# A change to a kernel

A Trainium2 kernel in raw Bass. Each change is traced through the code before it is run; then its result is given, and at the end why.

## The kernel

This version passes the check below. Parts that the changes do not touch are left out, as marked.

~~~python
import concourse.bass as bass
from concourse import mybir
from contextlib import ExitStack
import math
import struct
F32 = mybir.dt.float32
F16 = mybir.dt.float16
BF16 = mybir.dt.bfloat16
I32 = mybir.dt.int32
ALU = mybir.AluOpType
ACT = mybir.ActivationFunctionType
AX = mybir.AxisListType
def wait(engine, semaphore, value):
    if not isinstance(value, int) or value > 0:
        engine.wait_ge(semaphore, value)
def flamingo_kernel(nc, x, ctx_in, mask, g_xattn, g_ffn,
                    wv0, wk0, wq0, wo0, bo0, gate_w, sh_gate, sh_up, sh_down, rt_gate, rt_up, rt_down,
                    wq1, bq1, wkv1, bkv1, wo1, bo1, w_gate, w_up, w_down, out):
    B, S, E = x.shape
    S2 = ctx_in.shape[1]
    H = 16
    D0 = E // H
    D1 = wq1.shape[0] // H
    KC = 12
    KP = S2 // KC
    ROWS = H * S
    NTOK = B * S
    TT = NTOK // 128
    HALF = NTOK // 2
    G = 4
    HG = H // G
    GC = HG * S
    T0 = 8
    R0 = 2 * S
    HALF_ROWS = ROWS // 2
# ... lines 36 to 45 stand in the diff
    INNER0 = sh_gate.shape[1]
    IC = INNER0 // 128
# ... lines 48 to 53 stand in the diff
    W_SCALE = 2.0 ** 8
    ROUND = 1.5 * 2.0 ** 23
    LAST = B // 2 - 1
    EARLY = (B - 2) * S // 128
    ctx = ExitStack()
    with ctx:
        def sb(name, shape, dt=F32):
            return ctx.enter_context(nc.sbuf_tensor(name, shape, dt))
        sems = {}
        def sem(name):
            if name not in sems:
                sems[name] = ctx.enter_context(nc.semaphore(name))
            return sems[name]
        ident = sb("ident", [128, 128])
        ident16 = sb("ident16", [128, 128], F16)
        ones_f = sb("ones_f", [128, 128])
# ... lines 70 to 79 stand in the diff
        x_norm = sb("x_norm", [128, TT, E])
# ... lines 81 to 84 left out
        block_t = sb("block_t", [128, NTOK])
# ... lines 86 to 89 left out
        gate_w_sb = sb("gate_w_sb", [128, NE])
        g_w = sb("g_w", [128, NE + 1, INNER0])
        u_w = sb("u_w", [128, NE + 1, INNER0])
# ... lines 93 to 117 left out
        e_row = [sb(f"e_row{p}", [128, S2]) for p in range(2)]
        neg_max = sb("neg_max", [128, T0])
        row_sum = sb("row_sum", [128, T0])
# ... lines 121 to 128 stand in the diff
            size = 1
            for n in shape[1:]:
                size *= n
            words = size if dt in (F32, I32) else (size + 1) // 2
            t = region[0:shape[0], at[0]:at[0] + words]
            at[0] += words
            assert at[0] <= REGION, at[0]
            if dt is not F32:
                t = t.bitcast(dt)
            if len(shape) > 2:
# ... lines 139 to 148 stand in the diff
        any_row = [carve([KP, S]) for _ in range(2)]
        u_raw = [carve([128, R0]) for _ in range(2)]
        inv_b = carve([128, R0])
# ... lines 152 to 168 stand in the diff
        w8 = carve([128, 3, D0])
        block_diag = carve([128, 3, E])
        wo0_sb = carve([128, E])
# ... lines 172 to 192 stand in the diff
                   g_w[:].rearrange("p e i -> p (e i)")[0:KP, 0:KC * E].bitcast(F16)
                   .rearrange("p (c n e) -> p c n e", c=KC, n=2)]
# ... lines 195 to 199 left out
        at[0] = before_p1
# ... lines 201 to 216 left out
        at[0] = 0
# ... lines 218 to 224 left out
        turned_rows = nc.dram_tensor("turned_rows", [B, 128, 2, KC, 128], F16, kind="Internal").ap()
        inverse_rows = nc.dram_tensor("inverse_rows", [2, ROWS], F32, kind="Internal").ap()
        bank = ctx.enter_context(nc.psum_tensor("bank", [128, 8, 512], F32))
        U_BANK = 7
        T_BANK = 6
        def score_banks1(par, t):
            first = 3 * ((t + par) % 2)
# ... lines 232 to 237 left out
        def pair_chunks(u, cols):
            return pair_flat(u)[0:KP, 0:UC * 128].rearrange("p (c n) -> p c n", n=128)[:, :, 0:cols]
        block = ctx.enter_context(nc.Block())
# ... lines 241 to 246 stand in the diff
            k, at_b, at_par = RING0.index(what) - 2, b, par
# ... lines 248 to 272 left out
        def wait_apart(engine, name, *waits):
            for semaphore, count in waits:
                wait(engine, semaphore, count)
            engine.sem_inc(sem(f"passed_{name}"), 1)
        def batches(engine, body):
            body(0, 0, True, False)
            body(1, 1, False, False)
            with engine.Fori(1, LAST) as i:
                body(i * 2, 0, False, False)
                body(i * 2 + 1, 1, False, False)
            body(B - 2, 0, False, False)
            body(B - 1, 1, False, True)
        def per_use(b, par, n):
            if isinstance(b, int):
                return ((b - par) // 2 + 1) * n
            return (b - par) * (n // 2) + n
# ... lines 289 to 302 left out
        def load(engine, name, pairs):
            for dst, src in pairs:
                few = src.shape[-1] * src.shape[0] <= 1024 or len(src.shape) == 2 and src.shape[1] <= 8
                engine.dma_start(dst, src, allow_slow_non_contiguous=few).then_inc(sem(name), 16)
        def sync_load_context(sp, b, par):
            wait_apart(sp, "sp", (sem("low0"), b - 1))
            wait_apart(sp, "sp", (sem("c_sum0"), b - 1))
# ... lines 310 to 328 stand in the diff
        def sync_turned_out(sp, b):
            wait_apart(sp, "sp", (sem("ct_done0_1"), b + 1))
            sp.dma_start(turned_rows[b], c_t0).then_inc(sem("turned_out0"), 16)
        def sync_turned_in(sp, b, par, n):
            if n == 0:
                wait_apart(sp, "sp", (sem("scores1"), (b - 1) * T1))
            sp.dma_start(c_t1[par][:, n], turned_rows[b, :, n]).then_inc(sem("turned_in1"), 16)
        def sync_keep(sp, b, par, third):
            if third == 0:
                wait_apart(sp, "sp", (sem("pv_done1"), 4 * (b - 1)))
            part = slice(4 * third, 4 * third + 4)
# ... lines 340 to 342 left out
        def sync_turn1(sp, b, par, t):
            grp = 0 if t < GROUPS1[1][0] else 1
            first = GROUPS1[grp][0]
            if t == first:
                wait_apart(sp, "sp", (sem("pv_done1"), 4 * (b - 1) + 2 * grp + 2))
            wait_apart(sp, "sp", (sem("low_done1"), b * T1 + t + 1))
# ... lines 349 to 353 left out
            wait_apart(sp, "sp", (sem("inverse_row1"), 2 * b + grp + 1))
# ... lines 355 to 358 left out
            wait_apart(sp, "sp", (sem("inverse_out1"), (2 * b + grp + 1) * 16))
            wait_apart(sp, "sp", (sem("u_scaled1"), 2 * b + grp))
# ... lines 361 to 364 left out
        def _(sp):
            load(sp, "in_x", [(x_tok[:], x.rearrange("b s e -> (b s) e").rearrange("(t p) e -> p t e", p=128))])
            for n, w in enumerate((wq0, wk0, wv0)):
# ... lines 368 to 410 stand in the diff
                bq = bq1.rearrange("(k two p) -> two p k", two=2, p=D1)
                bkv = bkv1.rearrange("(k two part d) -> two part d k", two=2, part=2, d=D1)
                sp.wait_ge(sem("const_0"), 10)
                load(sp, "in_w1", [(bq1_pad[0:64, :, 0], bq[0]), (bq1_pad[64:128, :, 1], bq[1]),
                                   (bo1_col[:], bo1.rearrange("(e o) -> e o", o=1))])
                for two in range(2):
                    load(sp, "in_bv", [(bv1_col[64 * two:64 * two + 64], bkv[two, 1])])
                load(sp, "in_wf", [(wg_sb[:, 0], w_gate.rearrange("(j p) h -> p j h", p=128)),
                                   (wg_sb[:, 1], w_up.rearrange("(j p) h -> p j h", p=128)),
                                   (wg_sb[:, 2], w_down.rearrange("h (j p) -> h j p", p=128))])
            sync_split_out(sp, 0)
            sync_turned_out(sp, 0)
# ... lines 423 to 438 stand in the diff
            load(sp, "in_down0", [
# ... lines 440 to 471 left out
        def pool_rstd(pool, number, tiles_before, tiles):
            a, z = tiles
            pool.wait_ge(sem("ln_var"), tiles_before + z - a)
            pool.tensor_scalar(rstd[:, a:z], mean_var[:, a:z, 1], EPS, None, ALU.add).then_inc(sem("ln_eps"), 1)
            pool.wait_ge(sem("ln_eps"), number + 1)
            pool.tensor_tensor(rstd[:, a:z], rstd[:, a:z], half_neg[:, a:z], ALU.pow).then_inc(sem("ln_rstd"), 1)
# ... lines 478 to 481 left out
        @block.gpsimd
        def _(pool):
            for m in (bq1_pad, ident, ident16, ident_b, expert_row, spread_w, row_of):
                pool.memset(m[:], 0.0).then_inc(sem("const_0"), 1)
            for m in (ones_f, head_of):
                pool.memset(m[:], 1.0).then_inc(sem("const_0"), 1)
            pool.memset(half_neg[:], -0.5).then_inc(sem("const_0"), 1)
            pool.wait_ge(sem("const_0"), 10)
            for m in (ident, ident16, ident_b):
                pool.affine_select(out=m[:], in_=m[:], compare_op=ALU.not_equal, fill=1.0, base=0,
                                   pattern=[[-1, 128]], channel_multiplier=1).then_inc(sem("const"), 1)
            pool.affine_select(out=head_of[:], in_=head_of[:], compare_op=ALU.is_ge, fill=0.0, base=0,
# ... lines 494 to 504 stand in the diff
            pool.memset(c_split0[:], 0.0).then_inc(sem("pad0"), 1)
# ... lines 506 to 512 stand in the diff
                pool.memset(c_sum[p][:], 0.0).then_inc(sem("pv_zero"), 1)
            pool.wait_ge(sem("pv_zero"), 4)
            for p in range(2):
                pool.memset(c_pv[p][:, :, :, 0:1], 1.0).then_inc(sem("pv_const"), 1)
                pool.memset(c_sum[p][:, :, 0:1], float(KC)).then_inc(sem("pv_const"), 1)
            def split0(b, par):
                wait_apart(pool, "pool", (sem(f"ctx_in0_{par}"), per_use(b, par, 16)), (sem("ct_turned0"), 2 * b),
                           (sem("split_out0"), 16 * b))
                source = c_in[par][:].rearrange("p c (g d) -> p c g d", g=G)
                high, low = c_split0[0:KP, :, 0], c_split0[0:KP, :, 1]
                pool.tensor_copy(high, source).then_inc(sem("high0"), 1)
# ... lines 524 to 535 stand in the diff
                pool.tensor_copy(c_pv[par][:, :, :, 1:17], c_in[par][:].rearrange("p c (j d) -> p c j d", d=16))\
                    .then_inc(sem("c_pv0"), 1)
            def context_sum0(b, par):
                pool.tensor_tensor(sum_6[:], c_in[par][:, 0:6, :], c_in[par][:, 6:12, :], ALU.add).then_inc(sem("sum_step0"), 1)
                pool.wait_ge(sem("sum_step0"), b * 3 + 1)
                pool.tensor_tensor(sum_3[:], sum_6[:, 0:3, :], sum_6[:, 3:6, :], ALU.add).then_inc(sem("sum_step0"), 1)
# ... lines 542 to 546 left out
            def divide0(b, par, h):
# ... lines 548 to 550 left out
                pool.tensor_tensor(u0[:, par, h, :], u_raw[h][:], inv_b[:], ALU.mult).then_inc(sem("u_done0"), 1)
            split0(0, 0)
            mask0(0, 0)
# ... lines 554 to 563 stand in the diff
                if not last:
                    context_pv0(b + 1, 1 - par)
# ... lines 566 to 575 stand in the diff
            def low_weights(third):
                part = slice(3 * third, 3 * third + 3)
                for n, (w, split) in enumerate(((g_w, g_split), (u_w, u_split))):
                    pool.wait_ge(sem("gu_high"), 2 * third + n + 1)
# ... lines 580 to 587 stand in the diff
                pool.wait_ge(sem("hot_mask"), r + 1)
# ... lines 589 to 607 left out
            pe.wait_ge(sem("ln_norm"), TT * (layer + 1))
            wait(pe, sem("const"), 1)
# ... lines 610 to 612 left out
        def pe_block_turn(pe, ready, tiles, where, name="block_ready"):
            pe.wait_ge(sem(name), ready)
            for t in tiles:
                pe.transpose(where(t), block_t[:, 128 * t:128 * (t + 1)], ident[:]).then_inc(sem("block_turned"), 1)
        def pe_norm_half(pe, tiles):
# ... lines 618 to 651 stand in the diff
                pe.wait_ge(sem("c_sum0"), b + 1)
                pe.wait_ge(sem("any_row0"), b + 1)
            pe.wait_ge(sem("exp0"), b * (2 * NP) + (NP * h + i + 1))
            for c in (2 * i, 2 * i + 1):
                for j in range(4):
                    pe.matmul(bank[32 * j:32 * j + 32, U_BANK, 0:R0], c_pv[par][:, c, 4 * h + j, :],
                              p0[:, c, R0 * j:R0 * (j + 1)], start=(c == 0), stop=False)
            if i == NP - 1:
                for j in range(4):
                    last = pe.matmul(bank[32 * j:32 * j + 32, U_BANK, 0:R0].rearrange("p (h s) -> p h s", s=S),
                                     c_sum[par][:, 4 * h + j, :], any_row[par][:].unsqueeze(1).broadcast_to((KP, 2, S)),
                                     start=False, stop=True)
                last.then_inc(sem("pv_done0"), 1)
# ... lines 665 to 674 left out
        def pe_prep0(pe, b, n, place):
            pe.wait_ge(sem("low0"), b + 1)
            if isinstance(b, int) and b == 0 and n == 0:
                pe.wait_ge(sem("const"), 3)
            into = place.rearrange("p a b -> p (a b)").bitcast(F16)
# ... lines 680 to 687 left out
        def pe_turn1(pe, b, par, t, u, after_proj=False):
# ... lines 689 to 742 left out
        def _(pe):
            pe.wait_ge(sem("diag"), 3)
            pe.matmul(bank[:, 2, 0:E], block_diag[:, 0, :], block_diag[:, 1, :], start=True, stop=True)\
                .then_inc(sem("w0_made"), 1)
            pe_norm_t(pe, 0)
            pe.wait_ge(sem("in_w0"), 32)
            pe.transpose(bank[:, 3, 0:E], wo0_sb[:], ident[:]).then_inc(sem("w0_made"), 1)
            pe.wait_ge(sem("ln_t"), 2)
            pe.wait_ge(sem("w0_place"), 6)
            for n in range(2 * H):
# ... lines 753 to 759 stand in the diff
                    pe.wait_ge(sem("w0_place"), 6 + 4)
# ... lines 761 to 764 left out
                    last.then_inc(sem("w0_made"), 1)
                if n == 12:
                    pe.wait_ge(sem("w0_sb"), 2)
                    for k in range(2):
# ... lines 769 to 780 stand in the diff
            pe_prep0(pe, 1, 1, pair(1))
            def layer0(b, par, first, last):
                for h in range(2):
                    before = (b, par, 0) if h == 1 else (b - 1, 1 - par, 1)
# ... lines 785 to 795 stand in the diff
                        if i == 1 and not first:
                            wait_ring0(pe, b, par, "spread", h)
# ... lines 798 to 815 stand in the diff
            pe_proj0(pe, B, ring0("spread", 1))
# ... lines 817 to 822 left out
            def heads4(two, k, n, lhs, rhs, name):
                rows = slice(64 * two, 64 * two + 64)
# ... lines 825 to 838 left out
            pe.wait_ge(sem("in_ffn0"), 16 * 5)
# ... lines 840 to 1033 left out
            act.wait_ge(sem("st0"), b * (2 * NP) + (NP * h + i + 1))
# ... lines 1035 to 1056 left out
        def act_high1(act, b, par, t, u):
            grp = 0 if t < GROUPS1[1][0] else 1
            at = t - GROUPS1[grp][0]
# ... lines 1060 to 1072 left out
                act.wait_ge(sem("turned_out0"), 16 * b)
# ... lines 1074 to 1076 left out
        def _(act):
            def load_table(function):
                act.activation(warm[:], ones_f[:, 0:1], function).then_inc(sem("warm"), 1)
# ... lines 1080 to 1082 left out
            act.activation(tanh_g[:], gates[:], ACT.Tanh).then_inc(sem("tanh_g"), 1)
# ... lines 1084 to 1094 stand in the diff
            load_table(ACT.Exp)
            def layer0(b, par, first, last):
                for h in range(2):
                    for i in range(NP):
                        if i == NP - 1 and (h == 1 or not first):
                            act_u0(act, *((b, par, 0) if h == 1 else (b - 1, 1 - par, 1)))
                        act_exp0(act, b, par, h, i)
                        if h == 1 and i in (1, 3) and not (isinstance(b, int) and b + 2 >= B):
                            act_context0(act, b + 2, par, i // 2, ring0("prep", i // 2))
                        if h == 0 and i == 1 and par == 1 and not (isinstance(b, int) and b < 3):
                            act_block0(act, b - 1, ring0("spread", 0))
# ... lines 1106 to 1109 left out
            def gu_high(third):
                part = slice(3 * third, 3 * third + 3)
                for w, split in ((g_w, g_split), (u_w, u_split)):
                    act.copy(split[:, part, 0, :], w[:, part, :]).then_inc(sem("gu_high"), 1)
            act.wait_ge(sem("gu_scaled"), 2)
            act.wait_ge(sem("st0"), B * 2 * NP)
# ... lines 1116 to 1270 left out
        def dve_norm(dve, number, tiles):
            dve.wait_ge(sem("ln_rstd"), number + 1)
            for t in tiles:
                dve.tensor_scalar(x_norm[:, t, :], x_tok[:, t, :], mean_var[:, t, 0:1], rstd[:, t:t + 1],
                                  ALU.subtract, ALU.mult).then_inc(sem("ln_norm"), 1)
        def dve_residual(dve, turned, gate, tiles, where):
            dve.wait_ge(sem("block_turned"), turned)
            for t in tiles:
# ... lines 1279 to 1295 stand in the diff
                dve.tensor_copy(any_row[par][:], place[0:KP, 1, 0:S]).then_inc(sem("any_row0"), 1)
        def dve_inv0(dve, b, h, place):
            dve.wait_ge(sem("spread0"), b * 2 + (h + 1))
            if not (isinstance(b, int) and b == 0 and h == 0):
                dve.wait_ge(sem("u_done0"), b * 2 + h)
            dve.reciprocal(inv_b[:], place[:, 0, 0:R0]).then_inc(sem("inv0"), 1)
# ... lines 1302 to 1325 left out
        def dve_low1(dve, b, par, t):
# ... lines 1327 to 1331 left out
            dve.tensor_tensor(half[:, 1, :, 0:KP], e_row[(t + par) % 2][:].rearrange("p (c k) -> p c k", c=KC),
                              half[:, 0, :, 0:KP], ALU.subtract).then_inc(sem("low_done1"), 1)
        @block.vector
# ... lines 1335 to 1345 stand in the diff
                dve.tensor_tensor(block_diag[:, n, :].rearrange("p (h d) -> p h d", d=D0),
                                  w8[:, n, :].unsqueeze(1).broadcast_to((128, H, D0)),
# ... lines 1348 to 1355 stand in the diff
                                    bank[:, 2, 0:E].rearrange("p (g o d) -> p g o d", o=2, d=D0)[:, :, o, :])\
# ... lines 1357 to 1361 left out
                    .then_inc(sem("w0_place"), 1)
# ... lines 1363 to 1370 stand in the diff
            dve.wait_ge(sem("const_set"), 3)
# ... lines 1372 to 1392 stand in the diff
# ... lines 1393 to 1497 left out
                    dve.memset(half[:, n, :, KP:128], 0.0).then_inc(sem("const_set"), 1)
            dve.memset(lift[:], LIFT).then_inc(sem("const_set"), 1)
            dve.wait_ge(sem("const_set"), 8)
# ... lines 1501 to 1520 left out
                dve.wait_ge(sem("ln_norm"), 3 * TT + z)
# ... lines 1522 to 1596 left out
~~~

## The check

Each version is built for the chip and then run in the instruction-level simulator with its race detector on. The run must end, and the outputs must be finite and agree with the reference within bounds. A version can fail by a data race, a semaphore race, a deadlock, NaN or inf, wrong values, a read of memory that it has not written, or a refusal by the build. The simulator fills memory that was never written with NaN and refuses most reads of bytes that still belong to an earlier tile. The race detector takes semaphore waits and drains, with what follows from them, as order. Queue order serves between TensorE's matmuls and transposes, except in the row-tile case below; on another engine it does not order a compute instruction's write after an earlier compute instruction's read, whatever the distance. It also counts as data races, when nothing orders them, two engines on one PSUM bank and 32-partition quadrant, reads included; two matmuls from different row tiles of one tiling mode into one bank and quadrant; and two Pool instructions in which different Q7 cores both read or both write the same 16 partitions, the cores being counted from each operand's start partition. A wait on an engine's compute instruction covers its earlier compute instructions. Most reads of SBUF or PSUM bytes last written under another tensor's name are refused, padding included.

## Change 1, to the kernel above

~~~diff
--- before.py
+++ after.py
@@ -36,10 +36,10 @@
     NP = KC // 2
     FOLD = 64.0
     FOLD_MAX = 60000.0
-    MASKED = 1e9
-    MASK_ROW = 60000.0
+    MASKED = 1e19
+    RT = 64 + S
+    KS = 33 + 2 * D0
     HP = H // 2
-    KS = 33 + 2 * D0 + S
     T1 = ROWS // 128
     UC = KC // 2
     NE = gate_w.shape[1]
@@ -48,6 +48,7 @@
     INNER1 = w_gate.shape[0]
     JC = INNER1 // 128
     EPS = 1e-5
+    NEG = -1e20
     SCALE0 = float(E) ** -0.5
     SCALE1 = float(D1) ** -0.5
     LIFT = 14.0 * math.log(2.0)
@@ -70,10 +71,11 @@
         half_neg = sb("half_neg", [128, TT])
         head_of = sb("head_of", [128, H])
         inverse_row = sb("inverse_row", [4, 128])
-        row_of = sb("row_of", [S, HP, S], F16)
-        negc = sb("negc", [R0, 4], F16)
+        row_of = sb("row_of", [RT, H // 2, S], BF16)
+        negc = sb("negc", [RT, 4], F16)
         unfold = sb("unfold", [128, 4])
-        none_valid = sb("none_valid", [R0, 1], F16)
+        none_valid = sb("none_valid", [RT, 1], F16)
+        part_max = sb("part_max", [128, T0, 2])
         expert_id = sb("expert_id", [128, NE])
         expert_row = sb("expert_row", [NE, NE, 128], F16)
         x_tok = sb("x_tok", [128, TT, E])
@@ -121,8 +123,9 @@
         row_inv = sb("row_inv", [128, 2, T1])
         neg_shift = sb("neg_shift", [128, T1])
         lift = sb("lift", [128, 1])
-        mask_in = e_row[1][0:S].bitcast(I32)
-        REGION = 35080
+        masked = e_row[0][0:RT, :]
+        mask_in = e_row[1][0:RT].bitcast(I32)
+        REGION = 35072
         region = sb("region", [128, REGION])
         at = [0]
         def carve(shape, dt=F32):
@@ -139,10 +142,14 @@
                 dims = [f"d{n}" for n in range(len(shape) - 1)]
                 t = t.rearrange(f"p ({' '.join(dims)}) -> p {' '.join(dims)}", **dict(zip(dims, shape[1:])))
             return t
-        q0_flat = carve([KS, B * ROWS + 128 - R0], F16)
-        q0 = q0_flat[:, 0:B * ROWS].rearrange("q (b r) -> q b r", b=B)
-        c_stack = [carve([KS, HP, KC, 128], F16) for _ in range(2)]
-        hole_at = at[0]
+        q0 = carve([64 + KS, B, HP // 2, 2, 64], F16)
+        c_stack = [carve([64 + KS, HP // 2, KC, 128], F16) for _ in range(2)]
+        scores_end = at[0]
+        wo1_sb = carve([128, 8, 128])
+        wq1_sb = carve([128, 8, 128])
+        wk1_sb = carve([128, 8, 128])
+        wv1_sb = carve([128, 8, 128])
+        assert at[0] <= B * ROWS
         u0 = carve([128, 2, 2, R0])
         out0_w = carve([128, 4, 128])
         c_sum = [carve([KP, 8, 32]) for _ in range(2)]
@@ -152,17 +159,17 @@
         sum_3 = carve([KP, 3, E])
         sum_1 = carve([KP, E])
         split_at = B * ROWS + H * 128
-        c_split0, c_t0 = (w[:].rearrange("p e i -> p (e i)")[:, 0:KC * 128].bitcast(F16) for w in (g_w, u_w))
-        c_split0 = c_split0.rearrange("p (c n g d) -> p c n g d", c=KC, n=2, g=G)
-        c_t0 = c_t0.rearrange("p (n c k) -> p n c k", n=2, c=KC)
+        c_split0 = carve([128, KC, 2, G, 32], F16)
+        c_t0 = carve([128, 2, KC, 128], F16)
+        mask_flat = [carve([RT, S2 + 4], BF16) for _ in range(2)]
+        mask_bias = [m[:, 0:S2].rearrange("q (c k) -> q c k", c=KC) for m in mask_flat]
         before_p0 = at[0]
         p0 = carve([KP, KC, HALF_ROWS])
         after_p0 = at[0]
         c_pv = [carve([KP, KC, 8, 32]) for _ in range(2)]
         sum_6 = carve([KP, 6, E])
         spread_w = carve([128, 4, 32])
-        mask_rows = [carve([S, KC, 128], F16), e_row[0][0:S].bitcast(F16)[:, 0:KC * 128]
-                     .rearrange("p (c k) -> p c k", c=KC)]
+        q_now = [carve([64 + KS, HP // 2, 2, 64], F16) for _ in range(2)]
         at[0] = before_p0
         a_heads = carve([128, HP, 2, 64])
         v_heads = carve([128, 4, 128])
@@ -172,21 +179,15 @@
         wo0_t = carve([128, E])
         assert at[0] <= after_p0
         at[0] = 0
-        wo1_sb = carve([128, 8, 128])
-        wq1_sb = carve([128, 8, 128])
-        wk1_sb = carve([128, 8, 128])
-        wv1_sb = carve([128, 8, 128])
         wo1_t = carve([128, 8, 128])
-        queries_dead = at[0]
         d_w = carve([128, NE + 1, IC, 128])
         g_split = carve([128, NE + 1, 2, INNER0], F16)
         u_split = carve([128, NE + 1, 2, INNER0], F16)
-        scores_dead = at[0]
         d_split = carve([128, NE + 1, 2, IC, 128], F16)
+        assert at[0] <= scores_end
         at[0] = 0
         q1 = carve([128, 2, B, ROWS], F16)
         out1_w = carve([128, H, 128])
-        assert queries_dead <= (B - 3) * ROWS // 2 and scores_dead <= hole_at
         assert at[0] == split_at
         carve([128, KC, 2, E], F16)
         c_keep1 = [carve([128, KC, 2, E], F16)[0:KP],
@@ -241,6 +242,7 @@
         RING0 = [("s", 0, 0), ("s", 0, 1), ("spread", 0), ("s", 0, 2), ("s", 0, 3), ("s", 0, 4), ("s", 0, 5), ("neg", 0),
                  ("s", 1, 0), ("s", 1, 1), ("prep", 0), ("spread", 1), ("s", 1, 2), ("s", 1, 3), ("prep", 1),
                  ("s", 1, 4), ("s", 1, 5), ("neg", 1)]
+        ROWS_AT = (0, 1, 3, 4)
         def ring0(*what):
             return pair(RING0.index(what))
         def wait_ring0(pe, b, par, *what):
@@ -310,19 +312,21 @@
             sp.dma_start(c_in[par][:], ctx_in[b].rearrange("(p c) e -> p c e", c=KC)).then_inc(sem(f"ctx_in0_{par}"), 16)
         def sync_load_mask(sp, b):
             wait_apart(sp, "sp", (sem("mask_done"), b))
-            sp.dma_start(mask_in, mask[b, 0]).then_inc(sem("mask_in"), 16)
+            for at in (0, 64):
+                sp.dma_start(mask_in[at:at + S], mask[b, 0]).then_inc(sem("mask_in"), 16)
         def sync_stack(sp, b, par):
             wait_apart(sp, "sp", (sem("st0"), (b - 1) * (2 * NP)))
             wait_apart(sp, "sp", (sem("turned_out0"), 16 * (b + 1)))
-            wait_apart(sp, "sp", (sem("mask_done"), b + 1))
+            turned = turned_rows[b].rearrange("(g p) n c k -> p n g (c k)", p=2 * D0)
             for half in range(2):
-                pairs = slice(4 * half, 4 * half + 4)
-                turned = turned_rows[b].rearrange("(g p) n c k -> p n g (c k)", p=2 * D0)
                 for at, n in ((0, 0), (2 * D0, 1), (33, 0)):
-                    sp.dma_start(c_stack[par][at:at + 2 * D0, pairs].rearrange("p g c k -> p g (c k)"), turned[:, n, pairs])\
-                        .then_inc(sem(f"stack{par}_{half}"), 16)
-                sp.dma_start(c_stack[par][KS - S:KS, pairs], mask_rows[par].unsqueeze(1).broadcast_to((S, 4, KC, 128)))\
-                    .then_inc(sem(f"stack{par}_{half}"), 16)
+                    sp.dma_start(c_stack[par][64 * half + at:64 * half + at + 2 * D0].rearrange("p g c k -> p g (c k)"),
+                                 turned[:, n, 4 * half:4 * half + 4]).then_inc(sem(f"stack{par}_{half}"), 16)
+                if isinstance(b, int) and b == 0:
+                    sp.wait_ge(sem("q0_low"), 2 * H)
+                low = slice(64 * half, 64 * half + KS)
+                sp.dma_start(q_now[par][low].rearrange("p g o s -> p (g o s)"),
+                             q0[low, b].rearrange("p g o s -> p (g o s)")).then_inc(sem(f"stack{par}_{half}"), 16)
         def sync_split_out(sp, b):
             wait_apart(sp, "sp", (sem("low0"), b + 1))
             sp.dma_start(split_rows[b], c_split0[0:KP].rearrange("p c n g d -> p c n (g d)")).then_inc(sem("split_out0"), 16)
@@ -368,43 +372,37 @@
                 sp.dma_start(w8[:, n, :], w.unsqueeze(0).broadcast_to((H, D0, D0))).then_inc(sem("in_w8"), 16)
             load(sp, "in_w0", [(wo0_sb[:], wo0), (bo0_col[:], bo0.rearrange("(e o) -> e o", o=1))])
             sync_load_context(sp, 0, 0)
+            sp.wait_ge(sem("mask_gap"), 1)
             sync_load_mask(sp, 0)
             sync_load_context(sp, 1, 1)
             sp.wait_ge(sem("const_set"), 1)
             for p in range(2):
-                sp.dma_start(c_stack[p][32:33].rearrange("p g c k -> p g (c k)"),
-                             block_t[0:1, 0:KC * 64].bitcast(F16).unsqueeze(1).broadcast_to((1, HP, KC * 128)))\
-                    .then_inc(sem("stack_const"), 16)
-            sp.wait_ge(sem("const"), 6)
-            sp.dma_start(q0_flat[KS - S:KS, 0:B * ROWS].rearrange("q (n r) -> q n r", r=HALF_ROWS),
-                         row_of[:].rearrange("p h s -> p (h s)").unsqueeze(1).broadcast_to((S, 2 * B, HALF_ROWS)))\
-                .then_inc(sem("stack_const"), 16)
+                for at in (32, 96):
+                    sp.dma_start(c_stack[p][at:at + 1].rearrange("p g c k -> p g (c k)"),
+                                 block_t[0:1, 0:KC * 64].bitcast(F16).unsqueeze(1).broadcast_to((1, HP // 2, KC * 128)))\
+                        .then_inc(sem("stack_const"), 16)
             def layer0(b, par, first, last):
-                ahead = B - b if isinstance(b, int) else B
-                if ahead > 1:
-                    sync_stack(sp, b + 1, 1 - par)
-                if ahead > 3:
-                    sync_load_mask(sp, b + 3)
-                if ahead > 2:
-                    sync_split_out(sp, b + 2)
-                    sync_turned_out(sp, b + 2)
-                if ahead > 3:
-                    sync_load_context(sp, b + 3, 1 - par)
-                if ahead == 2:
-                    sp.wait_ge(sem("split_out0"), 16 * B)
-                    sp.wait_ge(sem("turned_out0"), 16 * B)
-                    load(sp, "in_ffn0", [(gate_w_sb[:], gate_w)])
-                    load_ffn0(g_w, rt_gate, sh_gate)
-                    load_ffn0(u_w, rt_up, sh_up)
-                    sp.wait_ge(sem("st0"), (B - 3) * 2 * NP)
+                if last:
                     load(sp, "in_w1", [(wo1_sb[:], wo1.rearrange("e (k p) -> e k p", p=128)),
                                        (wq1_sb[:], wq1.rearrange("(k p) e -> p k e", p=128))])
                     kv = wkv1.rearrange("(k two part d) e -> two part d k e", two=2, part=2, d=D1)
                     for two in range(2):
                         load(sp, "in_w1", [(wk1_sb[64 * two:64 * two + 64], kv[two, 0]),
                                            (wv1_sb[64 * two:64 * two + 64], kv[two, 1])])
-                if ahead == 1:
-                    load_small()
+                else:
+                    sync_stack(sp, b + 1, 1 - par)
+                    if not (isinstance(b, int) and b + 2 >= B):
+                        sync_load_context(sp, b + 2, par)
+                        sync_load_mask(sp, b + 2)
+                        sync_split_out(sp, b + 2)
+                        sync_turned_out(sp, b + 2)
+                    if first:
+                        load(sp, "in_ffn0", [(gate_w_sb[:], gate_w)])
+                        load_ffn0(g_w, rt_gate, sh_gate)
+                    elif isinstance(b, int) and b == 1:
+                        load_ffn0(u_w, rt_up, sh_up)
+                    elif isinstance(b, int):
+                        load_small()
             def load_ffn0(w, routed, shared):
                 load(sp, "in_ffn0", [(w[:, 0:NE, :], routed.rearrange("e h i -> h e i")), (w[:, NE, :], shared)])
             def load_small():
@@ -423,16 +421,8 @@
             sync_stack(sp, 0, 0)
             sync_load_mask(sp, 1)
             sync_split_out(sp, 1)
-            sync_load_context(sp, 2, 0)
-            sync_load_mask(sp, 2)
             sync_turned_out(sp, 1)
-            layer0(0, 0, True, False)
-            layer0(1, 1, False, False)
-            with sp.Fori(1, LAST - 1) as i:
-                layer0(i * 2, 0, False, False)
-                layer0(i * 2 + 1, 1, False, False)
-            for b in range(B - 4, B):
-                layer0(b, b % 2, False, b == B - 1)
+            batches(sp, layer0)
             sp.wait_ge(sem("split_out0"), 16 * B)
             sp.wait_ge(sem("turned_out0"), 16 * B)
             sp.wait_ge(sem("st0"), B * 2 * NP)
@@ -494,11 +484,13 @@
                                pattern=[[-D0, H]], channel_multiplier=1).then_inc(sem("const"), 1)
             pool.affine_select(out=spread_w[:], in_=spread_w[:], compare_op=ALU.not_equal, fill=1.0, base=0,
                                pattern=[[-32, 4], [0, 32]], channel_multiplier=1).then_inc(sem("const"), 1)
-            pool.affine_select(out=row_of[:], in_=row_of[:], compare_op=ALU.not_equal, fill=MASK_ROW, base=0,
-                               pattern=[[0, HP], [-1, S]], channel_multiplier=1).then_inc(sem("const"), 1)
+            pool.affine_select(out=row_of[:], in_=row_of[:], compare_op=ALU.not_equal, fill=1.0, base=0,
+                               pattern=[[0, H // 2], [-1, S]], channel_multiplier=1).then_inc(sem("const"), 1)
             pool.wait_ge(sem("const"), 6)
             pool.affine_select(out=head_of[:], in_=head_of[:], compare_op=ALU.is_ge, fill=0.0, base=D0 - 1,
                                pattern=[[D0, H]], channel_multiplier=-1).then_inc(sem("const"), 1)
+            pool.affine_select(out=row_of[:], in_=row_of[:], compare_op=ALU.not_equal, fill=1.0, base=-64,
+                               pattern=[[0, H // 2], [-1, S]], channel_multiplier=1).then_inc(sem("const"), 1)
             pool.affine_select(out=expert_row[:], in_=expert_row[:], compare_op=ALU.not_equal, fill=1.0, base=0,
                                pattern=[[-1, NE], [0, 128]], channel_multiplier=1).then_inc(sem("const"), 1)
             pool_rstd(pool, 0, 0, (0, TT))
@@ -506,7 +498,7 @@
             for e in range(NE):
                 pool.memset(expert_id[:, e:e + 1], float(e - NE)).then_inc(sem("const"), 1)
             for p in range(2):
-                pool.memset(mask_rows[p], 0.0).then_inc(sem("pad0"), 1)
+                pool.memset(mask_flat[p][:, S2:S2 + 4], 0.0).then_inc(sem("pad0"), 1)
             pool.wait_ge(sem("pad0"), 3)
             for p in range(2):
                 pool.memset(c_pv[p][:], 0.0).then_inc(sem("pv_zero"), 1)
@@ -524,12 +516,10 @@
                 pool.wait_ge(sem("high0"), b + 1)
                 pool.tensor_tensor(low, source, high, ALU.subtract).then_inc(sem("low0"), 1)
             def mask0(b, par):
-                wait_apart(pool, "pool", (sem("mask_in"), 16 * (b + 1)))
-                if not (isinstance(b, int) and b < 2):
-                    for half in range(2):
-                        wait_apart(pool, "pool", (sem(f"stack{par}_{half}"), per_use(b - 2, par, 64)))
-                pool.tensor_scalar(mask_rows[par][:, :, 0:KP], mask_in.rearrange("q (p c) -> q c p", c=KC),
-                                   0.0, -MASK_ROW, ALU.is_equal, ALU.mult).then_inc(sem("mask_done"), 1)
+                wait_apart(pool, "pool", (sem("mask_in"), (b + 1) * 32), (sem("part_max0"), 2 * T0 * (b - 1)),
+                           (sem("st0"), (b - 1) * (2 * NP)))
+                pool.tensor_scalar(mask_bias[par][:], mask_in.rearrange("q (p c) -> q c p", c=KC),
+                                   0.0, NEG, ALU.is_equal, ALU.mult).then_inc(sem("mask_done"), 1)
             def context_pv0(b, par):
                 wait_apart(pool, "pool", (sem(f"ctx_in0_{par}"), per_use(b, par, 16)), (sem("pv_done0"), 2 * (b - 1)),
                            (sem("pv_const"), 4))
@@ -554,10 +544,10 @@
             split0(1, 1)
             context_pv0(0, 0)
             context_sum0(0, 0)
-            mask0(1, 1)
             def layer0(b, par, first, last):
+                if not last:
+                    mask0(b + 1, 1 - par)
                 if not (isinstance(b, int) and b + 2 >= B):
-                    mask0(b + 2, par)
                     split0(b + 2, par)
                 if not first:
                     divide0(b - 1, 1 - par, 0)
@@ -566,10 +556,10 @@
                     context_sum0(b + 1, 1 - par)
                 if not first:
                     divide0(b - 1, 1 - par, 1)
-                if last:
+                if isinstance(b, int) and b >= B - 2:
                     pool.wait_ge(sem("in_ffn0"), 16 * 5)
-                    for w in (g_w, u_w):
-                        pool.tensor_scalar(w[:], w[:], W_SCALE, None, ALU.mult).then_inc(sem("gu_scaled"), 1)
+                    w = (g_w, u_w)[b - (B - 2)]
+                    pool.tensor_scalar(w[:], w[:], W_SCALE, None, ALU.mult).then_inc(sem("gu_scaled"), 1)
             batches(pool, layer0)
             divide0(B - 1, 1, 0)
             divide0(B - 1, 1, 1)
@@ -580,8 +570,9 @@
                     pool.tensor_tensor(split[:, part, 1, :], w[:, part, :], split[:, part, 0, :], ALU.subtract)\
                         .then_inc(sem("gu_low"), 1)
             low_weights(0)
+            pool_rstd(pool, 1, TT, (0, TT))
+            pool.wait_ge(sem("ln_norm"), 2 * TT)
             low_weights(1)
-            pool_rstd(pool, 1, TT, (0, TT))
             low_weights(2)
             def expert_tokens(r):
                 a, z = FFN_HALVES[r // NE]
@@ -618,34 +609,52 @@
             pe.wait_ge(sem("ln_norm"), TT * 2 + tiles[-1] + 1)
             for t in tiles:
                 pe.transpose(in_bank_7(t), x_norm[:, t, :], ident[:]).then_inc(sem("ln_turned"), 1)
-        def pe_rows0(pe, b, par, t):
-            if t % 4 == 0:
+        def pe_rows0(pe, b, par, t, k):
+            low = 64 * (t // 4)
+            if t % 4 == 0 and k == 0:
                 pe.wait_ge(sem(f"stack{par}_{t // 4}"), per_use(b, par, 64))
-            wait(pe, sem("max_done0"), b * T0 + t)
-            for k in range(3):
-                last = pe.matmul(bank[:, k, 0:4 * KP], q0_flat[0:KS, bass.ds(b * ROWS + R0 * t, 128)],
-                                 c_stack[par][0:KS, t, 4 * k:4 * k + 4, 0:KP], start=True, stop=True)
-            last.then_inc(sem("scores0"), 1)
+            if k != 1:
+                wait(pe, sem("part_max0"), 2 * (b * T0 + t - 1) + (1 if k == 0 else 2))
+            last = pe.matmul(bank[:, k, 0:4 * KP], q_now[par][low:low + KS, t % 4].rearrange("p o s -> p (o s)"),
+                             c_stack[par][low:low + KS, t % 4, 4 * k:4 * k + 4, 0:KP], start=True, stop=True)
+            if k != 0:
+                last.then_inc(sem("scores0"), 1)
         def pe_neg0(pe, b, par, h, place):
             pe.wait_ge(sem("negc0"), b * 2 + (h + 1))
             for t in range(4):
-                last = pe.matmul(place[:, 0, R0 * t:R0 * (t + 1)], negc[:, t:t + 1].broadcast_to((R0, 128)), ident16[0:R0, 0:R0],
-                                 start=True, stop=True)
+                last = pe.matmul(place[:, 0, R0 * t:R0 * (t + 1)].rearrange("p (o s) -> p o s", o=2),
+                                 negc[:, t:t + 1].broadcast_to((RT, 128)),
+                                 ident16[0:RT, :].rearrange("p (o s) -> p o s", o=2)[:, :, 0:S], start=True, stop=True)
             if h == 0:
-                last = pe.matmul(place[:, 1, 0:S], none_valid[:].broadcast_to((R0, 128)), ident16[0:R0, 0:S],
+                last = pe.matmul(place[:, 1, 0:S], none_valid[:].broadcast_to((RT, 128)), ident16[0:RT, 0:S],
                                  start=True, stop=True)
             last.then_inc(sem("neg_turned0"), 1)
-        def pe_st0(pe, b, par, h, i):
+        def pe_st0(pe, b, par, h, i, rows=None):
             wait_ring0(pe, b, par, "s", h, i)
             if i == 0:
                 pe.wait_ge(sem("neg_row0"), b * 2 + (h + 1))
-            for n in range(2):
+                pe.wait_ge(sem("mask_done"), b + 1)
+            low = 64 * h
+            into = ring0("s", h, i)
+            def masks(n):
                 c = 2 * i + n
-                for g in range(4):
-                    rows = HALF_ROWS * h + R0 * g
-                    last = pe.matmul(ring0("s", h, i)[:, n, R0 * g:R0 * (g + 1)], c_stack[par][0:KS, 4 * h + g, c, :],
-                                     q0[0:KS, b, rows:rows + R0], start=True, stop=True)
-            last.then_inc(sem("st0"), 1)
+                pe.matmul(into[:, n, 0:HALF_ROWS], mask_flat[par][low:low + S, KP * c:KP * c + 128],
+                          row_of[low:low + S].rearrange("p h s -> p (h s)"), start=True, stop=False)
+            def scores(n, pairs):
+                for g in pairs:
+                    last = pe.matmul(into[:, n, R0 * g:R0 * (g + 1)].rearrange("p (o s) -> p o s", o=2),
+                                     c_stack[par][low:low + KS, g, 2 * i + n, :], q_now[par][low:low + KS, g, :, 0:S],
+                                     start=False, stop=(g == 3))
+                return last
+            def beside(k):
+                if rows is not None:
+                    pe_rows0(pe, *rows, k)
+            masks(0)
+            scores(0, range(4))
+            masks(1)
+            scores(1, range(4)).then_inc(sem("st0"), 1)
+            for k in range(3):
+                beside(k)
         def pe_pv0(pe, b, par, h, i):
             if i == 0:
                 wait(pe, sem("u_raw0"), b * 2 + h)
@@ -753,7 +762,8 @@
                 h, half = n // 2, n % 2
                 if n >= 3:
                     pe.wait_ge(sem("q0_low"), n - 2)
-                pe.matmul(bank[0:64, n % 3, 0:HALF], a_heads[:, h // 2, h % 2],
+                low = 64 * (h // 8)
+                pe.matmul(bank[low:low + 64, n % 3, 0:HALF], a_heads[:, h // 2, h % 2],
                           x_norm_t[:, HALF * half:HALF * (half + 1)], start=True, stop=True)\
                     .then_inc(sem("q0_made"), 1)
                 if n == 8:
@@ -769,12 +779,12 @@
                         pe_prep0(pe, 0, k, pair(k))
             pe.wait_ge(sem("q0_low"), 2 * H)
             pe.wait_ge(sem("const_set"), 3)
-            pe.wait_ge(sem("stack_const"), 48)
+            pe.wait_ge(sem("stack_const"), 64)
             for t in range(4):
-                pe_rows0(pe, 0, 0, t)
+                for k in range(3):
+                    pe_rows0(pe, 0, 0, t, k)
             pe.wait_ge(sem("ct_done0_0"), 1)
             pe_neg0(pe, 0, 0, 0, pair(0))
-            pe_rows0(pe, 0, 0, 4)
             pe.wait_ge(sem("any_row0"), 1)
             pe_prep0(pe, 1, 0, pair(0))
             pe.wait_ge(sem("ct_done0_1"), 1)
@@ -785,11 +795,12 @@
                     after = (b, par, 1) if h == 0 else (b + 1, 1 - par, 0)
                     has_before, has_after = h == 1 or not first, h == 0 or not last
                     for i in range(NP):
-                        if has_before:
+                        if has_before and i >= 2:
                             pe_pv0(pe, *before, i)
-                        if i in (1, 4) and has_after:
-                            pe_rows0(pe, after[0], after[1], 4 * after[2] + (1 if i == 1 else 3))
-                        pe_st0(pe, b, par, h, i)
+                        rows = None
+                        if i in ROWS_AT and has_after:
+                            rows = (after[0], after[1], 4 * after[2] + ROWS_AT.index(i))
+                        pe_st0(pe, b, par, h, i, rows)
                         if i in (1, 3) and h == 1 and not (isinstance(b, int) and b + 2 >= B):
                             wait_ring0(pe, b, par, "prep", i // 2)
                             pe_prep0(pe, b + 2, i // 2, ring0("prep", i // 2))
@@ -798,18 +809,15 @@
                             pe_spread0(pe, b - 1, h, ring0("spread", h))
                             if h == 0 and par == 1 and not (isinstance(b, int) and b < 3):
                                 pe_proj0(pe, b - 1, ring0("spread", h))
-                        if i == 2:
-                            if has_after:
-                                pe_rows0(pe, after[0], after[1], 4 * after[2] + 2)
+                    pe_pv0(pe, b, par, h, 0)
                     if has_after:
                         wait_ring0(pe, b, par, "neg", h)
                         pe_neg0(pe, *after, ring0("neg", h))
-                    if not last:
-                        pe_rows0(pe, b + 1, 1 - par, 4 * h)
+                    pe_pv0(pe, b, par, h, 1)
             batches(pe, layer0)
             wait_ring0(pe, B, 0, "spread", 0)
             pe_spread0(pe, B - 1, 0, ring0("spread", 0))
-            for i in range(NP):
+            for i in range(2, NP):
                 pe_pv0(pe, B - 1, 1, 1, i)
             pe.wait_ge(sem("exp0"), B * 2 * NP)
             pe_spread0(pe, B - 1, 1, ring0("spread", 1))
@@ -1084,11 +1092,13 @@
             act_norm_t(act, 0)
             act.wait_ge(sem("w0_made"), 2)
             act.copy(wo0_t[:], bank[:, 3, 0:E]).then_inc(sem("w0_sb"), 1)
+            act.wait_ge(sem("const_set"), 2)
             for n in range(2 * H):
                 h, half = n // 2, n % 2
                 act.wait_ge(sem("q0_made"), n + 1)
-                act.copy(q0[0:33 + 2 * D0, 8 * half:8 * half + 8, S * h:S * (h + 1)],
-                         bank[0:33 + 2 * D0, n % 3, 0:HALF].rearrange("p (b s) -> p b s", s=S)).then_inc(sem("q0_high"), 1)
+                low, g = 64 * (h // 8), h % 8 // 2
+                act.copy(q0[low:low + KS, 8 * half:8 * half + 8, g, h % 2, 0:S],
+                         bank[low:low + KS, n % 3, 0:HALF].rearrange("p (b s) -> p b s", s=S)).then_inc(sem("q0_high"), 1)
                 if n == 10:
                     act.wait_ge(sem("w0_made"), 3)
                     act.copy(out0_w[:].rearrange("p a e -> p (a e)"), bank[:, 4, :]).then_inc(sem("w0_sb"), 1)
@@ -1279,17 +1289,28 @@
                 dve.scalar_tensor_tensor(x_tok[:, t, :], where(t), tanh_g[:, gate:gate + 1], x_tok[:, t, :],
                                          ALU.mult, ALU.add).then_inc(sem("residual"), 1)
         def dve_max0(dve, b, par, t):
-            dve.wait_ge(sem("scores0"), b * T0 + t + 1)
-            dve.tensor_reduce(neg_max[0:R0, t:t + 1], bank[0:R0, 0:3, 0:4 * KP], AX.XY, ALU.max, negate=True)\
+            if t == 0:
+                dve.wait_ge(sem("mask_done"), b + 1)
+            for part, (a, z) in enumerate(((0, 2), (2, 3))):
+                wait_apart(dve, "dve", (sem("scores0"), 2 * (b * T0 + t) + (part + 1)))
+                dve.tensor_tensor_reduce(out=masked[:, 4 * KP * a:4 * KP * z].rearrange("p (a k) -> p a k", a=z - a),
+                                         in0=bank[0:RT, a:z, 0:4 * KP],
+                                         in1=mask_bias[par][:, 4 * a:4 * z].rearrange("p (a c) k -> p a (c k)", a=z - a),
+                                         scale=-1.0, scalar=3.0e38, op0=ALU.add, op1=ALU.min,
+                                         accum_out=part_max[0:RT, t, part:part + 1]).then_inc(sem("part_max0"), 1)
+        def dve_neg0(dve, b, par, h, place):
+            dve.wait_ge(sem("part_max0"), 2 * (b * T0 + (4 * h + 4)))
+            tiles = slice(4 * h, 4 * h + 4)
+            dve.tensor_tensor(neg_max[0:RT, tiles], part_max[0:RT, tiles, 0], part_max[0:RT, tiles, 1], ALU.min)\
                 .then_inc(sem("max_done0"), 1)
-        def dve_neg0(dve, b, par, h, place):
-            dve.wait_ge(sem("max_done0"), b * T0 + (4 * h + 4))
+            dve.wait_ge(sem("max_done0"), b * 2 + (h + 1))
             if h == 0:
-                dve.scalar_tensor_tensor(none_valid[:], neg_max[0:R0, 0:1], MASKED, ones_f[0:R0, 0:1], ALU.is_ge, ALU.mult)
-            dve.scalar_tensor_tensor(negc[:], neg_max[0:R0, 4 * h:4 * h + 4], FOLD_MAX * FOLD, unfold[0:R0, :], ALU.min, ALU.mult)\
+                dve.scalar_tensor_tensor(none_valid[:], neg_max[0:RT, 0:1], MASKED, ones_f[0:RT, 0:1], ALU.is_ge, ALU.mult)
+            dve.scalar_tensor_tensor(negc[:], neg_max[0:RT, tiles], FOLD_MAX * FOLD, unfold[0:RT, :], ALU.min, ALU.mult)\
                 .then_inc(sem("negc0"), 1)
             dve.wait_ge(sem("neg_turned0"), b * 2 + (h + 1))
-            dve.tensor_copy(q0[32:33, b, HALF_ROWS * h:HALF_ROWS * (h + 1)], place[32:33, 0, 0:HALF_ROWS])\
+            row = slice(64 * h + 32, 64 * h + 33)
+            dve.tensor_copy(q_now[par][row, :, :, 0:S], place[row, 0, 0:HALF_ROWS].rearrange("p (g o s) -> p g o s", g=4, o=2))\
                 .then_inc(sem("neg_row0"), 1)
             if h == 0:
                 wait(dve, sem("pv_done0"), (b - 1) * 2)
@@ -1335,11 +1356,12 @@
         def _(dve):
             fold_twice = struct.unpack("<f", struct.pack("<I", 0x54005400))[0]
             dve.memset(block_t[0:1, 0:KC * 64], fold_twice).then_inc(sem("const_set"), 1)
-            dve.memset(q0_flat[:, B * ROWS:], 0.0).then_inc(sem("const_set"), 1)
+            dve.memset(e_row[1][32:64], 0.0).then_inc(sem("mask_gap"), 1)
+            dve.memset(q0.rearrange("p b g o s -> p (b g o s)").bitcast(F32), 0.0).then_inc(sem("const_set"), 1)
             dve.memset(unfold[:], 1.0 / FOLD).then_inc(sem("const_set"), 1)
             dve_stats(dve, 0, range(TT))
             dve.wait_ge(sem("in_w8"), 16 * 3)
-            dve.wait_ge(sem("const"), 8)
+            dve.wait_ge(sem("const"), 9)
             dve.memset(a_heads[:], 0.0).then_inc(sem("v_const"), 1)
             dve.memset(v_heads[:], 0.0).then_inc(sem("v_const"), 1)
             for n in range(3):
@@ -1348,8 +1370,8 @@
                                   head_of[:].unsqueeze(2).broadcast_to((128, H, D0)), ALU.mult).then_inc(sem("diag"), 1)
             dve_norm(dve, 0, range(TT))
             dve.wait_ge(sem("diag"), 3)
+            dve.wait_ge(sem("w0_made"), 1)
             dve.wait_ge(sem("v_const"), 2)
-            dve.wait_ge(sem("w0_made"), 1)
             for at in (0, 2 * D0, 33):
                 for o in range(2):
                     dve.tensor_copy(a_heads[:, :, o, at + D0 * o:at + D0 * (o + 1)],
@@ -1363,8 +1385,9 @@
             for n in range(2 * H):
                 h, half = n // 2, n % 2
                 dve.wait_ge(sem("q0_high"), n + 1)
-                low = q0[32:33 + 2 * D0, 8 * half:8 * half + 8, S * h:S * (h + 1)]
-                dve.tensor_tensor(low, bank[32:33 + 2 * D0, n % 3, 0:HALF].rearrange("p (b s) -> p b s", s=S), low,
+                at, g = 64 * (h // 8), h % 8 // 2
+                low = q0[at + 32:at + KS, 8 * half:8 * half + 8, g, h % 2, 0:S]
+                dve.tensor_tensor(low, bank[at + 32:at + KS, n % 3, 0:HALF].rearrange("p (b s) -> p b s", s=S), low,
                                   ALU.subtract).then_inc(sem("q0_low"), 1)
                 if n == 12:
                     dve_context(dve, (0, 1))
@@ -1372,21 +1395,17 @@
             for t in range(4):
                 dve_max0(dve, 0, 0, t)
             dve_neg0(dve, 0, 0, 0, pair(0))
-            dve_max0(dve, 0, 0, 4)
             def layer0(b, par, first, last):
                 for h in range(2):
                     after = (b, par, 1) if h == 0 else (b + 1, 1 - par, 0)
                     has_after = h == 0 or not last
+                    for t in range(4):
+                        if has_after:
+                            dve_max0(dve, after[0], after[1], 4 * after[2] + t)
+                        if t == 1 and not first:
+                            dve_inv0(dve, b - 1, h, ring0("spread", h))
                     if has_after:
-                        dve_max0(dve, after[0], after[1], 4 * after[2] + 1)
-                    if not first:
-                        dve_inv0(dve, b - 1, h, ring0("spread", h))
-                    if has_after:
-                        for t in (2, 3):
-                            dve_max0(dve, after[0], after[1], 4 * after[2] + t)
                         dve_neg0(dve, *after, ring0("neg", h))
-                    if not last:
-                        dve_max0(dve, b + 1, 1 - par, 4 * h)
             batches(dve, layer0)
             for h in range(2):
                 dve_inv0(dve, B - 1, h, ring0("spread", h))
~~~

### Trace

1. Diff in order.
- Constants: MASKED 1e19, NEG -1e20, RT = 64+S, KS = 33+2*D0.
- Small tensors: `row_of` (BF16), `negc`, `none_valid`, new `part_max`, `masked` in e_row[0], `mask_in` widened to RT rows, REGION 35072.
- Region: q0 and c_stack are folded to partitions 0 and 64; layer-1 weights sit after `scores_end`; c_split0 and c_t0 leave g_w/u_w; new mask_flat and q_now.
- SP: two mask DMAs, q_now DMA per half, four const rows, `batches` schedule.
- Pool: row_of for both halves, mask_flat padding, mask0 as an additive bias, gu_scaled split, rstd order.
- PE: rows0 per bank, masks in st0, pv0 shifted. ACT/DVE: q0 copies, tensor_tensor_reduce in two parts, neg0. DVE setup: gap memset, q0 memset, const 9.

2. Sizes. `8*half:8*half+8` gives B=16. E=128, H=16, D0=8, KS=49. `low_weights` gives NE+1=9. S must be a multiple of 8. New q0 is 16\*4\*2\*64/2 = 4096 words; two c_stack of 3072 give scores_end=10240. The four weights give 14336, and `assert at[0] <= B * ROWS` needs 256\*S >= 14336, so S>=56. The old q0 tail of 128-R0 and REGION 35080 fit S=56: 7176+12288+2432+5376+6144+768+128+768 = 35080 exactly. So S=56, ROWS=896, HALF=448, RT=120.

3. Does the region still fit? 14336 + u0 448 + out0_w 512 + c_sum 512 + any_row 112 + u_raw 224 + inv_b 112 + sum_3 384 + sum_1 128 = 16768. c_split0 and c_t0 add 3072: 19840. The mask slice `KP*c:KP*c+128` at c=11 needs 11KP+128 <= 12KP+4, so KP>=124; with 124, mask_flat takes 746\*2: 21332. p0 5376: 26708; c_pv 6144: 32852; sum_6, spread_w: 33748; q_now 512: 34260, under 35072. The other overlay is 1024+36\*INNER0 <= 10240, exact at INNER0=256. Layer-1 carves are left out. Outside the region, part_max adds 64 bytes and REGION gives back 32; the small tensors keep their widths. KP itself is fixed only by left-out shapes.

4. Is all of q_now written? The DMA copies q0[low:low+49, b] with all 512 elements. q0 is zeroed by `dve.memset(q0...)`, the second const_set; ACT waits const_set 2 before copying. Columns 56..63 stay zero. Row 32 comes from a_heads column 32, which is zero, as 33, 16 and 0 are the blocks' starts. SP waits q0_low 32 before the first copy. The rows that PE reads, `low:low+KS`, are written throughout.

5. Can a q_now copy hit a reader? `sync_stack(b)` waits st0 >= 12(b-1), so batch b-2, same parity, is finished. For b=2 that is 12. The DVE write of row 64h+32 precedes st0 through neg_row0. It follows the half's four rows0 tiles, since neg0 waits part_max0 16b+8h+8. Each stack semaphore gets three plus one DMAs, 64, as per_use asks. Ordered.

6. Banks 0..2. Tile t, k=0 waits part_max0 2(t-1)+1, when banks 0 and 1 have been read; k=1 follows; k=2 waits 2(t-1)+2. scores0 rises at k=1 and k=2, and DVE waits 2t+1 then 2t+2. For b=1,t=0: k=0 waits 15, k=2 waits 16, DVE waits 17 and 18. Tile 3 to 4 changes row tile from 0 to 64, but the k=0 wait lies behind DVE's reads of both earlier results, so bank 1 is safe too. DVE reads 0..1 while PE writes 2, which are different banks.

7. Do the rewrites of `masked` race on DVE? Part 0 of tile t waits scores0 from k=1, behind PE's wait for part 0 of t-1. Part 1 is closed by k=2 in the same way. part_max rewrites come after the max_done0 wait; neg_max and negc after neg_turned0.

8. Mask buffers. The mask DMAs write rows 0..55 and 64..119. Rows 56..63 come from `dve.memset(e_row[1][32:64])`, same tensor, and SP waits mask_gap. mask0 waits 32(b+1), and the next load waits mask_done. mask_bias[par] was last used by b-2: part_max0 16(b-1) and st0 12(b-1) cover both readers. The last four columns are the pad0 memset, three increments as awaited.

9. row_of: base 0 fills p==s, base -64 fills p-64==s. The second follows the const 6 wait. PE's mask_done wait is on a later Pool instruction and covers both. DVE's 9 is the old 8 plus one.

10. Values. Stationary is 2\*64 columns, so PSUM rows are 64\*o+s, matching mask_bias. (score+bias)\*-1 under min gives the negated maximum; masked rows give 1e20 >= 1e19. The fp16 negc is clamped to 60000. pe_neg0 gathers rows through ident16 columns 0..55 and 64..119. In st0 the mask matmul starts 448 columns and the four score matmuls add with start=False. The Trainium skill's PSUM page says such writes add where the bit is set; both use row tile 64h. A masked key's exponent goes to 0, and all-masked rows use any_row.

11. Operands: DVE reads one PSUM tensor and an SBUF bf16 one; ACT starts at 0 or 64 with 49 partitions, DVE at 32 or 96 with 17. The PSUM output of h>=8 starts at 64. Legal.

12. pv0 shift: could ACT overwrite p0 too early? pv 0 and 1 of a half are issued before the next half's st0(0); pv i>=2 before st0(i). ACT's st0 wait therefore still covers the readers. pv(b,h,0) waits u_raw0 2b+h, made by act_u0 before exp 5, which needs pv_done0 issued at PE's i=5 before st0(5). No cycle. Four exit pvs (2..5) complete the last half.

13. A cycle over SP and Pool? At b=2, Pool mask0(3) needs st0 24 and the mask loaded in SP's layer 1. SP stack(3) needs st0 24 and turned_out 64, issued in layer 1. Context(4) needs c_sum0 3, done in Pool's layer 1. Mask(4) needs mask_done 4, just made. split0(4) needs ct_turned0 8, from PE layer 1. turned_out(4) needs PE's prep in h=1, whose rows0(3) needs only stack(3). At start, mask(1) needs mask_done 1, and stack(0) needs q0_low only. It advances.

14. End. in_ffn0 gets 1+2+2 DMAs at b=0 and 1: 80, as awaited. g_w and u_w no longer hold layer-0 data. gu_scaled reaches 2 at b=15. in_w1 lands in 10240..14336, which layer 0 does not use. Pool's new ln_norm wait of 14 follows its own rstd. load_small at b=14 has its destinations left out. SP still waits split_out0 and turned_out0 256 before reuse.

15. Weighing: no printed line gives a fault. The riskiest new access is DVE's row-32/96 write into q_now, beside its DMA and PE readers; it is closed by the part_max0 wait before and neg_row0 after. What remains is in left-out lines: layer-1 overlays, load_small's destinations. The forecast is a pass.

Verdict before the run: it passes the check (chance of passing: 79 in 100).

### Result

The version passed the check. It also gave the right result on a Trainium2 chip.

## Why change 1 passed

A near version failed with a data race:

~~~text
RaceCondition: Serialization hazard (Pool instruction with Q7 core 2 writing SBUF partitions 32-47 then Pool instruction with Q7 core 0 writing SBUF partitions 32-47): the earlier instruction is Pool instruction #11 and engine Pool is only synchronized with Pool instructions through #4 when the current instruction issues; two Q7 cores both reading, or both writing, the same 16 SBUF partitions at the same time can corrupt data and hang the Pool engine (seen on trn2 hardware). Make the Pool engine wait for the earlier instruction's completion before it issues the current one.
Earlier instruction:
[cut]
~~~

From that version to this one (the hunks that bear on the fault; 4 others are left out):

~~~diff
--- before.py
+++ after.py
@@ -374,5 +373,5 @@
             load(sp, "in_w0", [(wo0_sb[:], wo0), (bo0_col[:], bo0.rearrange("(e o) -> e o", o=1))])
             sync_load_context(sp, 0, 0)
-            sp.wait_ge(sem("const_0"), 11)
+            sp.wait_ge(sem("mask_gap"), 1)
             sync_load_mask(sp, 0)
             sync_load_context(sp, 1, 1)
@@ -410,5 +409,5 @@
                 bq = bq1.rearrange("(k two p) -> two p k", two=2, p=D1)
                 bkv = bkv1.rearrange("(k two part d) -> two part d k", two=2, part=2, d=D1)
-                sp.wait_ge(sem("const_0"), 11)
+                sp.wait_ge(sem("const_0"), 10)
                 load(sp, "in_w1", [(bq1_pad[0:64, :, 0], bq[0]), (bq1_pad[64:128, :, 1], bq[1]),
                                    (bo1_col[:], bo1.rearrange("(e o) -> e o", o=1))])
@@ -475,9 +474,8 @@
             for m in (bq1_pad, ident, ident16, ident_b, expert_row, spread_w, row_of):
                 pool.memset(m[:], 0.0).then_inc(sem("const_0"), 1)
-            pool.memset(e_row[1][32:64], 0.0).then_inc(sem("const_0"), 1)
             for m in (ones_f, head_of):
                 pool.memset(m[:], 1.0).then_inc(sem("const_0"), 1)
             pool.memset(half_neg[:], -0.5).then_inc(sem("const_0"), 1)
-            pool.wait_ge(sem("const_0"), 11)
+            pool.wait_ge(sem("const_0"), 10)
             for m in (ident, ident16, ident_b):
                 pool.affine_select(out=m[:], in_=m[:], compare_op=ALU.not_equal, fill=1.0, base=0,
@@ -1355,4 +1357,5 @@
             fold_twice = struct.unpack("<f", struct.pack("<I", 0x54005400))[0]
             dve.memset(block_t[0:1, 0:KC * 64], fold_twice).then_inc(sem("const_set"), 1)
+            dve.memset(e_row[1][32:64], 0.0).then_inc(sem("mask_gap"), 1)
             dve.memset(q0.rearrange("p b g o s -> p (b g o s)").bitcast(F32), 0.0).then_inc(sem("const_set"), 1)
             dve.memset(unfold[:], 1.0 / FOLD).then_inc(sem("const_set"), 1)
~~~

The place that could most easily break is the zero fill of the unloaded mask rows 56 to 63. `dve.memset(e_row[1][32:64], 0.0)` does it on DVE, and `sp.wait_ge(sem("mask_gap"), 1)` puts it before the mask DMAs. With S = 56 those DMAs write rows 0 to 55 and 64 to 119.

The near version did the same fill with `pool.memset(e_row[1][32:64], 0.0)`, after the memsets of `bq1_pad` through `row_of` and with no wait between. Cores are counted from the operand's start partition, so the fill gives partitions 32-47 to core 0. A memset from partition 0 that reaches them gives them to core 2. The message reports exactly that: core 2, then core 0, writing 32-47, with Pool synchronized only through #4 while the earlier is #11. The earlier instruction is likely the memset of `row_of` (120 rows); the shown text cuts off its name. The rule comes from the check and the message, with the core count as a settled fact.

Here the printed Pool compute operands start at partition 0, so each core keeps its own 16 partitions. `const_0` counts 7 + 2 + 1 = 10, as `pool.wait_ge(sem("const_0"), 10)` asks; the near version's eleventh increment went with its memset.

The trace in hindsight. The forecast was right. Step 8 came nearest to the deciding line: it names the DVE memset and the `mask_gap` wait. It proves only that the bytes are written, and no step asks which Q7 cores a Pool fill from partition 32 would use. Step 15 ranks another access, the row 32/96 write into `q_now`, as riskiest.

Step 13 is false in "stack(0) needs q0_low only": `sync_stack` also waits `turned_out0` for 16*(0+1) = 16, which the preceding `sync_turned_out(sp, 0)` supplies, so no cycle follows. It is also false in "whose rows0(3) needs only stack(3)": `pe_rows0` waits `part_max0` as well, and for batch 3 DVE raises that only after `mask_done` 4, which Pool's mask0(3) supplies, so again no cycle follows. The other numbers recount correctly, among them 35080, 34260 and the waits 15 to 18.

Steps 3 and 14 left layer-1 carves and the destinations of `load_small` to unprinted lines; the pass settles these for this build.

To carry over. When a small fill at a nonzero start partition is added, check which engine runs it: on Pool, count the Q7 cores from that start and compare with every earlier Pool instruction not yet waited for. Then check that the consumer is ordered after the fill by a semaphore wait or a drain, or by what follows from them.
